# First version of a fused depthwise causal convolution, residual, GRU scan and second residual, written in raw Bass with hand-placed semaphores on all five engines

A Trainium2 kernel in raw Bass, reviewed for correctness before it was run.

## The reference

~~~python
import numpy as np
import jax
import jax.numpy as jnp
def _softmax(x, axis=-1):
    return jax.nn.softmax(x, axis=axis)
def _gelu(x):
    return jax.nn.gelu(x, approximate=True)
def _silu(x):
    return jax.nn.silu(x)
def _sigmoid(x):
    return jax.nn.sigmoid(x)
def _layernorm(x, axis=-1, eps=1e-05):
    m = jnp.mean(x, axis=axis, keepdims=True)
    v = jnp.var(x, axis=axis, keepdims=True)
    return (x - m) / jnp.sqrt(v + eps)
def _scatter_add(tgt, idx, src, axis=0):
    return tgt.at[idx].add(src)
def _segment_sum(src, seg, n):
    return jax.ops.segment_sum(src, seg, n)
kernel_name = 'mk_cond_resid_d2_seqx_r4_ea204d'
def setup_inputs(seed: int=0):
    np.random.seed(seed)
    _w = jnp.asarray
    def _rec_inputs():
        import jax
        import jax.numpy as jnp
        _rk = jax.random.key(seed)
        x = -0.000125 + 0.9999 * jax.random.normal(jax.random.fold_in(_rk, 1), (16, 256, 512), jnp.float32)
        _lenS = 256 - jax.random.randint(jax.random.fold_in(_rk, 7), (16,), 0, max(1, 256 // 4) + 1, jnp.int32)
        _lenS2 = 256 - jax.random.randint(jax.random.fold_in(_rk, 8), (16,), 0, max(1, 256 // 4) + 1, jnp.int32)
        cond_2048 = 0.000782532 + 0.100527 * jax.random.normal(jax.random.fold_in(_rk, 11), (16, 512), jnp.float32)
        return (x, cond_2048)
    x, cond_2048 = _rec_inputs()
    def _L0_cond_setup():
        import jax, jax.numpy as jnp
        import numpy as np
        key = jax.random.key(seed)
        k1, k2 = jax.random.split(key)
        B, T, C, K = (4, 1024, 512, 4)
        x = jax.random.normal(k1, (B, T, C), dtype=jnp.float32)
        w = jax.random.normal(k2, (K, 1, C), dtype=jnp.float32) * 0.1
        return {'x': x, 'w': w}
    _L0_cond_all = _L0_cond_setup()
    _L0_cond_in = {k: v for k, v in _L0_cond_all.items() if k in ()}
    del _L0_cond_all
    def _L1_cond_setup():
        import jax, jax.numpy as jnp
        import numpy as np
        B, T, D = (16, 128, 512)
        key = jax.random.key(seed)
        k0, k1, k2, k3 = jax.random.split(key, 4)
        scale = 1.0 / np.sqrt(D)
        return {'initial_state': jax.random.normal(k0, (B, D), jnp.float32), 'inputs': jax.random.normal(k1, (B, T, D), jnp.float32), 'W_ih': jax.random.normal(k2, (D, 3 * D), jnp.float32) * scale, 'W_hh': jax.random.normal(k3, (D, 3 * D), jnp.float32) * scale, 'b_ih': jnp.zeros((3 * D,), jnp.float32), 'b_hh': jnp.zeros((3 * D,), jnp.float32)}
    _L1_cond_all = _L1_cond_setup()
    _L1_cond_in = {k: v for k, v in _L1_cond_all.items() if k in ('W_ih', 'W_hh', 'b_ih', 'b_hh')}
    del _L1_cond_all
    return {'x': x, 'cond_2048': cond_2048, 'L1_cond_W_ih': _L1_cond_in['W_ih'], 'L1_cond_W_hh': _L1_cond_in['W_hh'], 'L1_cond_b_ih': _L1_cond_in['b_ih'], 'L1_cond_b_hh': _L1_cond_in['b_hh']}
def reference(x, cond_2048, L1_cond_W_ih, L1_cond_W_hh, L1_cond_b_ih, L1_cond_b_hh):
    import jax
    import jax.numpy as jnp
    def _L0_cond_ref(x, w):
        import jax, jax.numpy as jnp
        import numpy as np
        K = w.shape[0]
        C = x.shape[-1]
        y = jax.lax.conv_general_dilated(x, w, window_strides=(1,), padding=[(K - 1, 0)], dimension_numbers=('NHC', 'HIO', 'NHC'), feature_group_count=C)
        return y
    def _L1_cond_ref(initial_state, inputs, W_ih, W_hh, b_ih, b_hh):
        import jax, jax.numpy as jnp
        import numpy as np
        B, T, D = (16, 128, 512)
        def cell(h, x):
            gi = x @ W_ih + b_ih
            gh = h @ W_hh + b_hh
            i_r, i_z, i_n = jnp.split(gi, 3, axis=-1)
            h_r, h_z, h_n = jnp.split(gh, 3, axis=-1)
            r = jax.nn.sigmoid(i_r + h_r)
            z = jax.nn.sigmoid(i_z + h_z)
            n = jnp.tanh(i_n + r * h_n)
            h_new = (1.0 - z) * n + z * h
            return (h_new, h_new)
        xs = jnp.swapaxes(inputs, 0, 1)
        _, hs = jax.lax.scan(cell, initial_state, xs)
        return jnp.swapaxes(hs, 0, 1)
    x = x + _L0_cond_ref(x, cond_2048[:, None, :])
    x = x + _L1_cond_ref(cond_2048, x, L1_cond_W_ih, L1_cond_W_hh, L1_cond_b_ih, L1_cond_b_hh)
    return x
_drawn_inputs = setup_inputs
def setup_inputs(seed=0):
    import zlib
    import numpy as np
    out = dict(_drawn_inputs(seed))
    spreads = {'L1_cond_b_ih': (0.0, 0.1), 'L1_cond_b_hh': (0.0, 0.1)}
    factors = {}
    for name, (base, spread) in spreads.items():
        noise = np.random.default_rng([zlib.crc32(name.encode()), seed]).standard_normal(out[name].shape)
        drawn = base * np.exp(spread * noise) if base else spread * noise
        out[name] = jnp.asarray(drawn.astype(out[name].dtype))
    for name, factor in factors.items():
        out[name] = (out[name] * factor).astype(out[name].dtype)
    return out
~~~

## The kernel

A first version; none has passed the check yet.

The kernel computes x + conv(x), runs a GRU over 256 steps on that result, and adds each hidden state to it. Time is cut into 18 blocks, so the convolution and input projection of later blocks fill gaps in the recurrence. The recurrent product goes into four 32-partition groups of one PSUM bank, and 32x32 vector transposes return it to feature-major layout. Interleaved pairs let one scan instruction compute `r*h_n + i_n` and another `(1-z)*n + z*h`.

~~~python
import concourse.bass as bass
from concourse import mybir
from contextlib import ExitStack
F32 = mybir.dt.float32
ALU = mybir.AluOpType
ACT = mybir.ActivationFunctionType
P = 128
J, C, D = 4, 4, 32
B, T, F = 16, 256, 512
K = 16
R, Z, N = 0, 1, 2
CB = C * B
BLOCKS = [4, 4, 8] + [16] * 15
STARTS = [sum(BLOCKS[:k]) for k in range(len(BLOCKS))]
NB = len(BLOCKS)
TB = max(BLOCKS)
RING = 4
def build(nc, x, cond, w_ih, w_hh, b_ih, b_hh, out):
    assert sum(BLOCKS) == T and J * D == P
    ctx = ExitStack()
    with ctx:
        def sb(name, shape):
            return ctx.enter_context(nc.sbuf_tensor(name, shape, F32))
        def pb(name):
            return ctx.enter_context(nc.psum_tensor(name, [P, 512], F32))
        def sem(name):
            return ctx.enter_context(nc.semaphore(name))
        xs = sb("xs", [P, C, (K - 1 + T) * B])
        x1 = sb("x1", [P, RING, C, TB * B])
        wih = sb("wih", [P, C, 3 * C, P])
        whh = sb("whh", [P, C, 3 * F])
        cnd = sb("cnd", [P, C, B])
        bih = sb("bih", [P, 3 * C])
        bhh = sb("bhh", [P, 3 * C])
        bsum = sb("bsum", [P, 3 * C])
        bhn = sb("bhn", [P, C, B])
        girz = sb("girz", [P, 2, 2, C, TB * B])
        gin = sb("gin", [P, 2, TB, CB, 2])
        rp = sb("rp", [P, CB, 2])
        an = sb("an", [P, CB, 2])
        zcp = sb("zcp", [P, CB, 2])
        nzh = sb("nzh", [P, CB, 2])
        hp = sb("hp", [P, 2, CB, 2])
        gt = sb("gt", [P, 3, P])
        ur = sb("ur", [P, CB])
        uz = sb("uz", [P, CB])
        zz = sb("zz", [P, CB])
        pg = pb("pg")
        pgi = [pb(f"pgi{i}") for i in range(2)]
        s_wih, s_whh, s_small, s_xl = sem("s_wih"), sem("s_whh"), sem("s_small"), [sem(f"s_xl{k}") for k in range(NB)]
        s_out = [sem(f"s_out{k}") for k in range(NB)]
        s_init = sem("s_init")
        s_bias = sem("s_bias")
        s_cv = sem("s_cv")
        s_gi = sem("s_gi")
        s_ev = sem("s_ev")
        s_gh = sem("s_gh")
        s_tr = sem("s_tr")
        s_ur = sem("s_ur")
        s_hn = sem("s_hn")
        s_uz = sem("s_uz")
        s_r = sem("s_r")
        s_zc = sem("s_zc")
        s_z = sem("s_z")
        s_zh = sem("s_zh")
        s_an = sem("s_an")
        s_n = sem("s_n")
        s_h = sem("s_h")
        s_o = sem("s_o")
        block = ctx.enter_context(nc.Block())
        def h_of(t):
            return hp[:, (t + 1) % 2, :, 1]
        step_of = [(k, t - STARTS[k]) for k in range(NB) for t in range(STARTS[k], STARTS[k] + BLOCKS[k])]
        NCV = C * K
        NU = 3 * C
        def share(total, n, i):
            return range(total * i // n, total * (i + 1) // n)
        @block.sync
        def _(sp):
            sp.dma_start(cnd[:, :, :], cond).then_inc(s_small, 16)
            sp.dma_start(bih[:, :], b_ih).then_inc(s_small, 16)
            sp.dma_start(bhh[:, :], b_hh).then_inc(s_small, 16)
            for k in range(NB):
                a, n = STARTS[k], BLOCKS[k]
                sp.dma_start(xs[:, :, (K - 1 + a) * B:(K - 1 + a + n) * B],
                             x[:, :, a * B:(a + n) * B]).then_inc(s_xl[k], 16)
            for k in range(NB):
                a, n = STARTS[k], BLOCKS[k]
                sp.wait_ge(s_o, a + n)
                sp.dma_start(out[:, :, a * B:(a + n) * B], x1[:, k % RING, :, 0:n * B]).then_inc(s_out[k], 16)
            for k in range(NB):
                sp.wait_ge(s_out[k], 16)
        @block.gpsimd
        def _(pool):
            pool.memset(xs[:, :, 0:(K - 1) * B], 0.0).then_inc(s_init, 1)
            pool.memset(rp[:, :, :], 0.0).then_inc(s_init, 1)
            pool.memset(zcp[:, :, :], 0.0).then_inc(s_init, 1)
            for t in range(T):
                k, i = step_of[t]
                pool.wait_ge(s_z, t + 1)
                if t:
                    pool.wait_ge(s_h, t + 1)
                pool.tensor_tensor(nzh[:, :, 1], zz[:, :], h_of(t - 1), ALU.mult).then_inc(s_zh, 1)
                pool.wait_ge(s_h, t + 2)
                o = x1[:, k % RING, :, i * B:(i + 1) * B]
                pool.tensor_tensor(o, o, h_of(t).rearrange("p (c b) -> p c b", c=C), ALU.add).then_inc(s_o, 1)
        @block.tensor
        def _(pe):
            def product(k, q):
                n = BLOCKS[k] * B
                u, c = divmod(q, C)
                v = NU * k + u
                if c == 0 and v >= 2:
                    pe.wait_ge(s_ev, v - 1)
                if q == 0:
                    pe.wait_ge(s_cv, NCV * (k + 1))
                m = pe.matmul(pgi[v % 2][:, 0:n], wih[:, c, u, :], x1[:, k % RING, c, 0:n],
                              start=c == 0, stop=c == C - 1)
                if c == C - 1:
                    m.then_inc(s_gi, 1)
            pe.wait_ge(s_wih, 16)
            for q in range(NU * C):
                product(0, q)
            pe.wait_ge(s_whh, 16)
            pe.wait_ge(s_bias, 9)
            for t in range(T):
                pe.wait_ge(s_h, t + 1)
                for c in range(C):
                    for j in range(J):
                        m = pe.matmul(pg[D * j:D * j + B, 0:3 * P].rearrange("p (g n) -> p g n", g=3),
                                      hp[:, t % 2, B * c:B * (c + 1), 1],
                                      whh[:, c, :].rearrange("p (g j n) -> p j g n", g=3, j=J)[:, j],
                                      start=c == 0, stop=c == C - 1)
                m.then_inc(s_gh, 1)
                k, i = step_of[t]
                if k + 1 < NB:
                    for q in share(NU * C, BLOCKS[k], i):
                        product(k + 1, q)
        @block.scalar
        def _(act):
            act.dma_start(wih[:, :, :, :], w_ih).then_inc(s_wih, 16)
            act.dma_start(whh[:, :, :], w_hh).then_inc(s_whh, 16)
            act.wait_ge(s_bias, 9)
            def copy(k, u):
                n = BLOCKS[k] * B
                v = NU * k + u
                g, c = divmod(u, C)
                act.wait_ge(s_gi, v + 1)
                if g == N:
                    o = gin[:, k % 2, 0:BLOCKS[k], c * B:(c + 1) * B, 1]
                else:
                    o = girz[:, k % 2, g, c, 0:n].rearrange("p (t b) -> p t b", b=B)
                act.activation(o, pgi[v % 2][:, 0:n].rearrange("p (t b) -> p t b", b=B), ACT.Identity, bias=bsum[:, u:u + 1]).then_inc(s_ev, 1)
            for u in range(NU):
                copy(0, u)
            for t in range(T):
                k, i = step_of[t]
                act.wait_ge(s_ur, t + 1)
                act.activation(rp[:, :, 1], ur[:, :], ACT.Sigmoid).then_inc(s_r, 1)
                act.wait_ge(s_uz, t + 1)
                act.activation(zz[:, :], uz[:, :], ACT.Sigmoid).then_inc(s_z, 1)
                act.activation(zcp[:, :, 1], uz[:, :], ACT.Sigmoid, scale=-1.0).then_inc(s_zc, 1)
                act.wait_ge(s_an, t + 1)
                act.activation(nzh[:, :, 0], an[:, :, 1], ACT.Tanh).then_inc(s_n, 1)
                if k + 1 < NB:
                    n = BLOCKS[k]
                    for u in range(NU):
                        if (u + 1) * C - 1 in share(NU * C, n, i):
                            copy(k + 1, u)
        @block.vector
        def _(dve):
            trs = [0]
            def conv(k, q):
                a, n = STARTS[k], BLOCKS[k]
                tap, c = divmod(q, C)
                if q == 0:
                    dve.wait_ge(s_xl[k], 16)
                    if k >= RING:
                        dve.wait_ge(s_out[k - RING], 16)
                if tap:
                    dve.wait_ge(s_cv, NCV * k + q - C + 1)
                o = x1[:, k % RING, c, 0:n * B]
                add = o if tap else xs[:, c, (K - 1 + a) * B:(K - 1 + a + n) * B]
                dve.scalar_tensor_tensor(o, xs[:, c, (a + tap) * B:(a + tap + n) * B], cnd[:, c, tap:tap + 1],
                                         add, ALU.mult, ALU.add).then_inc(s_cv, 1)
            def transpose(g):
                dve.transpose(gt[:, g, :], pg[:, g * P:(g + 1) * P]).then_inc(s_tr, 1)
                trs[0] += 1
                return trs[0]
            def product(g):
                return gt[:, g, :].rearrange("p (c r) -> p c r", c=C)[:, :, 0:B]
            dve.wait_ge(s_small, 48)
            dve.memset(pg[:, :], 0.0).then_inc(s_bias, 1)
            dve.tensor_tensor(bsum[:, 0:2 * C], bih[:, 0:2 * C], bhh[:, 0:2 * C], ALU.add).then_inc(s_bias, 1)
            dve.tensor_copy(bsum[:, 2 * C:], bih[:, 2 * C:]).then_inc(s_bias, 1)
            dve.memset(bhn[:, :, :], 0.0).then_inc(s_bias, 1)
            dve.wait_ge(s_bias, 4)
            for c in range(C):
                dve.tensor_scalar(bhn[:, c, :], bhn[:, c, :], bhh[:, 2 * C + c:2 * C + c + 1], None,
                                  ALU.add).then_inc(s_bias, 1)
            dve.memset(an[:, :, :], 0.0).then_inc(s_bias, 1)
            dve.wait_ge(s_init, 3)
            dve.tensor_copy(h_of(-1), cnd[:, :, :].rearrange("p c b -> p (c b)")).then_inc(s_h, 1)
            for k in range(2):
                for q in range(NCV):
                    conv(k, q)
            for t in range(T):
                k, i = step_of[t]
                todo = list(share(NCV, BLOCKS[k], i)) if k + 2 < NB else []
                early = todo[:(3 * len(todo) + 3) // 4]
                for q in early:
                    conv(k + 2, q)
                at = slice(i * B, (i + 1) * B)
                dve.wait_ge(s_gh, t + 1)
                nr = transpose(R)
                nn = transpose(N)
                nz = transpose(Z)
                if i == 0:
                    dve.wait_ge(s_ev, NU * (k + 1))
                dve.wait_ge(s_tr, nr)
                dve.tensor_tensor(ur[:, :].rearrange("p (c b) -> p c b", c=C), product(R),
                                  girz[:, k % 2, R, :, at], ALU.add).then_inc(s_ur, 1)
                dve.wait_ge(s_tr, nn)
                dve.tensor_tensor(gin[:, k % 2, i, :, 0].rearrange("p (c b) -> p c b", c=C), product(N), bhn[:, :, :],
                                  ALU.add).then_inc(s_hn, 1)
                dve.wait_ge(s_tr, nz)
                dve.tensor_tensor(uz[:, :].rearrange("p (c b) -> p c b", c=C), product(Z),
                                  girz[:, k % 2, Z, :, at], ALU.add).then_inc(s_uz, 1)
                dve.wait_ge(s_r, t + 1)
                dve.wait_ge(s_hn, t + 1)
                dve.tensor_tensor_scan(an[:, :, :].rearrange("p n s -> p (n s)"),
                                       rp[:, :, :].rearrange("p n s -> p (n s)"),
                                       gin[:, k % 2, i, :, :].rearrange("p n s -> p (n s)"),
                                       0.0, ALU.mult, ALU.add).then_inc(s_an, 1)
                for q in todo[len(early):]:
                    conv(k + 2, q)
                dve.wait_ge(s_n, t + 1)
                dve.wait_ge(s_zc, t + 1)
                dve.wait_ge(s_zh, t + 1)
                if t:
                    dve.wait_ge(s_o, t)
                dve.tensor_tensor_scan(hp[:, (t + 1) % 2, :, :].rearrange("p n s -> p (n s)"),
                                       zcp[:, :, :].rearrange("p n s -> p (n s)"),
                                       nzh[:, :, :].rearrange("p n s -> p (n s)"),
                                       0.0, ALU.mult, ALU.add).then_inc(s_h, 1)
def kernel(x, cond_2048, L1_cond_W_ih, L1_cond_W_hh, L1_cond_b_ih, L1_cond_b_hh):
    import numpy as np
    import concourse.bacc as bacc
    from concourse.bass_utils import run_bass_kernel_spmd
    def rows(a):
        return np.ascontiguousarray(np.asarray(a).reshape(J, C, D, -1).transpose(0, 2, 1, 3).reshape(P, C, -1))
    def bias(b):
        return np.ascontiguousarray(np.asarray(b).reshape(3, J, C, D).transpose(1, 3, 0, 2).reshape(P, 3 * C))
    w_ih = rows(L1_cond_W_ih).reshape(P, C, 3, J, C, D).transpose(0, 1, 2, 4, 3, 5).reshape(P, C, 3 * C, P)
    arrays = {
        "x": rows(np.asarray(x).transpose(2, 1, 0).reshape(F, T * B)),
        "cond": rows(np.asarray(cond_2048).T),
        "w_ih": np.ascontiguousarray(w_ih),
        "w_hh": rows(L1_cond_W_hh),
        "b_ih": bias(L1_cond_b_ih),
        "b_hh": bias(L1_cond_b_hh),
    }
    nc = bacc.Bacc("TRN2", target_bir_lowering=False, num_devices=1)
    args = [nc.dram_tensor(n, a.shape, F32, kind="ExternalInput").ap() for n, a in arrays.items()]
    out = nc.dram_tensor("out", (P, C, T * B), F32, kind="ExternalOutput").ap()
    build(nc, *args, out)
    r = run_bass_kernel_spmd(nc, [arrays], core_ids=[0])
    got = r.results[0]["out"].reshape(J, D, C, T, B).transpose(4, 3, 0, 2, 1)
    return np.ascontiguousarray(got.reshape(B, T, F))
~~~

## The check

The check is the build for the chip, then a run in the instruction-level simulator with its race detector on. The run must end, and the outputs must be finite and agree with the reference within bounds. The ways it can end:

A. it passes
B. a data race: two accesses to the same memory (SBUF, PSUM or DRAM) that nothing orders, a PSUM bank conflict among them
C. a semaphore race: a wait that different increments can meet, or an increment or clear that is not ordered with a wait and can change what the wait sees
D. deadlock or hang: instructions wait on each other for ever, whether the build finds the cycle, the simulator stops, or the run times out
E. NaN or inf turns up in an output or on the way
F. wrong values: finite, but they differ from the reference by more than the check allows
G. a read of memory that was never written or still holds another tile's data, or an access out of bounds
H. the build refuses the kernel: no space, an operand or instruction that the hardware rules do not allow, or a check of the builder such as low-precision accumulation
I. the chip stops the program with an error

## The review, before the run

**Recurrent product, `pg`.** Each `j` writes partitions `D*j:D*j+B`, and `start=c == 0` opens one group per 32-partition quadrant. The Trainium skill's page "PSUM — Partial Sum Buffer" limits a start's clearing to the bank times the quadrants written, so the four interleaved groups do not disturb each other. Rows 16–31 of each quadrant are read by the transposes; `dve.memset(pg[:, :], 0.0)` fills them, and PE waits `s_bias` 9. The increments are 3 + 1 + 4 + 1 = 9. PE rewrites `pg` only after `s_h >= t+1`, and DVE has waited for all three transposes by then.

**Layout.** `gt[32j+d, g, 32c+b]` equals `pg[32j+b, 128g+32c+d]`, which is feature (j, c, d) of gate g. `rows`, `bias`, the `w_ih` permutation and the output transpose all use that order. This relies on `transpose` handling 32x32 blocks in place, as "VectorE: DVE Perf Modes" describes.

**Scans.** Slot 0 of `rp` and `zcp` is zero, so state restarts as `h_n` or `n`. Slot 1 gives `r*h_n + i_n` and `(1-z)*n + z*h`. `bsum` omits the hidden bias for N, and `bhn` carries it inside the product with r. This is correct.

**`hp`.** The scan at t overwrites h(t-2). Its readers are PE at t-1 (`s_gh`), the Pool multiply at t-1 (`s_zh`) and the Pool add at t-2 (`dve.wait_ge(s_o, t)`). At t=0 Pool has no `s_h` wait, but `s_z` follows `s_uz`, `s_gh` and PE's `s_h >= 1`. Slot 0 of `hp[:, 0]` is unwritten at first and is not read.

**`x1` ring of 4.** `conv(k)` waits `s_out[k-4]`. That output needs `s_o` to reach the end of block k-4. `conv(k+2)` runs during block k and so needs block k-2, finished earlier: no cycle. PE's reads of a slot end before Pool adds to it, through `s_gi`, `s_ev`, DVE's `NU * (k + 1)` wait and `s_h`.

**Convolution.** Tap q waits `NCV * k + q - C + 1`, exactly the same chunk's previous tap. The xs index `a + tap` is time `a + tap - 15`. The zero pad is covered by `s_init` 3; each x block has its own semaphore.

**`pgi`.** Product v waits `s_ev >= v-1`, which means copy v-2 is done. A block of 4 issues three products per step; the third needs the first's copy. ACT performs that after this step's tanh, which needs only matmuls already issued. `share` assigns each copy to the step holding its last matmul.

**`girz`, `gin`.** `copy(k+1)` writes the slot block k-1 used. ACT has seen `s_ur`, `s_uz` and `s_an` for a later step.

**Small buffers.** `ur` is freed by `s_r`, `uz` by `s_zc`, `zz` by `s_zh`, `an` by `s_n`, and `gt` by the same chains. `bhn` and the `an` memset reach DVE's later uses through PE's `s_bias` wait.

**Semaphores.** Each counter has one producing engine. `s_small` takes three DMAs and is awaited only at its full 48. About 57 semaphores are used.

**Space.** About 174 KB per partition and three PSUM banks, which fits.

**Numerics.** Everything is fp32; `1-z` is sigmoid(-u). All vector operands start at partition 0.

**Doubtful.** ACT writes `nzh[:, :, 0]` while Pool writes `nzh[:, :, 1]` with no order between them. The bytes are disjoint, so only a checker using bounding ranges would object.

Least trusted is the matmul into `pg[D*j:D*j+B, ...]` at start partition 96 with no explicit tile position, together with the fp32 transpose from PSUM. "TensorE: Matmul & The Clock Gate" allows column positions 0/32/64/96, and M=16 fits one. What remains is whether the builder infers the position.

Chances: A 74%, B 7%, C 1%, D 3%, E 1%, F 4%, G 1%, H 8%, I 1%.

Forecast: A.

## The result

The version passed the check.

## Why

The pass says that the build accepted the kernel, the run ended, the race detector found nothing and the outputs agreed. No earlier try and no run with a part left out is shown. The reasons below come from reading the code, and every broken variant named is not run.

**Recurrent bank.** Sixteen matmuls per step write `pg[D * j:D * j + B, 0:3 * P]`, and four accumulation groups are open at once. They sit in four different 32-partition groups, so each `start=c == 0` leaves the others alone. Only the last matmul raises `s_gh`. That covers the other fifteen because matmuls complete in program order. The next step's writes wait on `pe.wait_ge(s_h, t + 1)`, and within a step DVE raises `s_h` only after `dve.wait_ge(s_tr, nz)`, when all three transposes have read `pg`. Open groups in different columns of one 32-partition group would have shared a zero region: a later start clears the written-bits, not the data, of an earlier group, whose next matmul then overwrites its partial sum.

**Unused rows.** The transposes read all 128 partitions, but the matmuls write 16 of each 32. `dve.memset(pg[:, :], 0.0)` fills the rest before PE passes `pe.wait_ge(s_bias, 9)`. `product(g)` then keeps columns `0:B` of each block.

**Projection banks.** `pe.wait_ge(s_ev, v - 1)` means that copies 0 to v-2 are done, so the bank that product v writes is free. With `v - 2`, product v could start while copy v-2 still reads the bank. In a block of 4 a step issues three products, and the third needs the first one's copy. ACT reaches that copy after the step's tanh, which needs nothing that PE issues after the recurrent matmuls of the same step. No cycle arises.

**The `x1` ring.** `conv(k + 2)` runs during block k and waits on `s_out[k - 2]`, because RING is 4. That block's hidden states are complete by then. With RING at 2, `conv(2)` at step 0 would wait on `s_out[0]`. SP issues that store only after `s_o` reaches 4, and Pool's adds need hidden states that DVE produces later in its own order. That would hang.

**In-place residual.** Pool adds h to `x1` only after `pool.wait_ge(s_h, t + 2)`. The projection matmuls that read that block are already done. Their copies raised `s_ev` to `NU * (k + 1)`, for which DVE waited at the first step of the block.

**Hidden state.** The scan at step t overwrites h(t-2). PE's read at t-1 is covered by `s_gh`, Pool's multiply by `s_zh`, and Pool's add by `dve.wait_ge(s_o, t)`. That last wait covers adds 0 to t-1, one more than this buffer strictly needs.

**Scan algebra.** Slot 0 of `rp` and `zcp` is zero, so each pair restarts. Slot 1 then gives `r * h_n + i_n` and `(1-z) * n + z * h`. `bsum` leaves `b_hh` out of gate N and `bhn` adds it before the multiplication by r, as the reference does. Adding both biases for N into `bsum` would have given finite values that differ from the reference.

**What the pass does not settle.** It does not show which waits are redundant. It shows that the builder and simulator accepted the fp32 `dve.transpose` from PSUM and the output at partition 96, but not by what rule. ACT's write of `nzh[:, :, 0]` beside Pool's of `nzh[:, :, 1]` was not reported, which fits disjoint bytes. No tool text is shown that says how the detector compares them.

## On a chip

The Trainium skill's "VectorE: DVE Perf Modes" warns that dense completion increments from several engines can deadlock on trn2, and this kernel raises semaphores from PE, ACT, DVE and Pool in every one of 256 steps; whether the simulator models that is not shown. How closely the chip's sigmoid and tanh tables match the simulator over the recurrence is not shown either.

## The review in hindsight

The forecast was right. What decided it was tracing the main reused buffers to named waits: the `hp` paragraph lists three readers of h(t-2) with one semaphore each, and the `x1` paragraph shows that `conv(k+2)` waits on the store of block k-2, which is finished earlier. The 9 increments of `s_bias` and the three products per step of a 4-step block were also counted out.

The doubts were put in fair places. The partition-96 output, the fp32 transpose from PSUM and the unordered `nzh` halves are points that the printed code alone cannot close, and all three were accepted.

One gap is real. The review relies on `s_gh` to release `hp`, and the kernel relies on it to hand `pg` to the transposes, but the review never says that `m.then_inc(s_gh, 1)` sits on only the last of sixteen matmuls. The step holds because matmuls finish in program order, and that should have been stated. The "Small buffers" line is also compressed: for `rp`, `zcp` and `nzh` it gives nothing, although the reuse of `rp` rests on ACT's `s_an` wait and that of `zcp` on the chain from `s_h` through PE, `s_gh` and DVE's `s_ur` to ACT.

## What to carry to other kernels

When a ring is filled ahead of use, subtract: filling block k+2 during block k with RING slots waits on block k+2-RING, and that block must be able to finish without the work that comes after the wait. When several accumulation groups, each with its own start, are open at once in a PSUM bank, check that each has its own 32-partition group and that rows read but not written by matmuls are filled first. When one increment stands for many matmuls, check that it is on the last one issued.
